# A change to a kernel

A Trainium2 kernel in raw Bass. Each change is traced through the code before it is run; then its result is given, and at the end why.

## The inputs

The reference program's inputs, by name, type and shape:

~~~text
x: float32 [8, 128, 256]
fside_S2_0: float32 [128]
ctx_2048: float32 [8, 128, 256]
L0_attn_Wq: float32 [256, 256]
L0_attn_Wk: float32 [256, 64]
L0_attn_Wv: float32 [256, 64]
L0_attn_Wo: float32 [256, 256]
L0_xattn_k: float32 [16, 256]
L0_ffn_w1: float32 [1024, 256]
L0_ffn_w2: float32 [1024, 256]
L0_ffn_w3: float32 [256, 1024]
~~~

## The kernel

This version passes the check below. Parts that the changes do not touch are left out, as marked.

~~~python
import concourse.bass as bass
import concourse.mybir as mybir
from contextlib import ExitStack
F32 = mybir.dt.float32
BF16 = mybir.dt.bfloat16
F16 = mybir.dt.float16
I8 = mybir.dt.int8
ALU = mybir.AluOpType
ACT = mybir.ActivationFunctionType
AX = mybir.AxisListType
P = 128
B = 8
C = 256
CK = C // P
NH, NKV, HD = 16, 4, 16
GRP = NH // NKV
QKW = (NH + NKV) * HD
QKVW = QKW + NKV * HD
PARTS = 6
AUG = 6
STK = PARTS * HD + AUG
VC = 32
NV = 5
NRING = 4
G, NI = 16, 8
U = 4
FF = 1024
FK = FF // P
QG = 64
QB = 127.0
LN_EPS = 1e-5
Q_EPS = 1e-5
X_LIFT, H_LIFT = 11, 8
T_COS, T_SIN, T_ID, T_MASK, T_AUG, T_SEL = 0, QKW, 2 * QKW, 2 * QKW + P, 2 * QKW + 2 * P, 2 * QKW + 2 * P + (NH + NKV) * AUG
T_END = T_SEL + NH
def at_step(stage, b, *which):
    if 0 <= b < B:
        stage(b, *which)
STATS_GROUPS = (slice(0, 1), slice(1, 2), slice(2, 4), slice(4, B))
def stats_group(b):
    return [n for n, seqs in enumerate(STATS_GROUPS) if seqs.start <= b < seqs.stop][0]
def decoder_layer(nc, x, ctx_t, skip, filt, wqkv, wo, w1t, w2t, w3t, table, out):
    with ExitStack() as stack:
        def sb(name, shape, dt=F32):
            return stack.enter_context(nc.sbuf_tensor(name, shape, dt))
        sems = {}
        def sem(name):
            if name not in sems:
                sems[name] = stack.enter_context(nc.semaphore(name))
            return sems[name]
        tab = sb("tab", [P, T_END])
        ident_bf = sb("ident_bf", [P, P], BF16)
        neg_ident_bf = sb("neg_ident_bf", [P, P], BF16)
        mask_bf = sb("mask_bf", [P, P], BF16)
        sel_bf = sb("sel_bf", [P, NH, P], BF16)
        blank = sb("blank", [P, 512], BF16)
        half_neg = sb("half_neg", [P, B])
        mean_ones = sb("mean_ones", [P, P])
        xs = sb("xs", [P, B, C])
        wqkv_s = sb("wqkv_s", [P, CK, QKVW])
        wo_s = sb("wo_s", [P, CK, C])
        st1 = sb("st1", [P, B, 6])
        mv1 = sb("mv1", [P, B, 2])
        ve1 = sb("ve1", [P, B])
        rs1 = sb("rs1", [P, B])
        xn = sb("xn", [P, 2, C])
        xnT = sb("xnT", [P, 2, CK, P])
        raw = sb("raw", [P, 2, QKVW])
        rot_a = sb("rot_a", [P, QKW])
        rot_b = sb("rot_b", [P, QKW])
        rot = sb("rot", [P, 2, QKW])
        rest = sb("rest", [P, 2, QKW])
        qk = [sb(f"qk{i}", [P, NH + NKV, STK], BF16) for i in range(2)]
        vaug = sb("vaug", [P, NV, NKV, VC])
        qT = sb("qT", [P, 2, NH, P], BF16)
        kT = sb("kT", [P, 2, NKV, P], BF16)
        nmax = sb("nmax", [P, 2, NH])
        nm_parts = sb("nm_parts", [P, 2, P], BF16)
        nmT = sb("nmT", [P, 2, P], BF16)
        pT = sb("pT", [P, 2, NH, P])
        pv = sb("pv", [P, 2, GRP, P])
        rl = sb("rl", [P, 2, NH])
        at = sb("at", [P, 2, C])
        atT = sb("atT", [P, 2, CK, P])
        st2 = sb("st2", [P, 2, 6])
        mv2 = sb("mv2", [P, 2, 2])
        ve2 = sb("ve2", [P, 2])
        rs2 = sb("rs2", [P, 2])
        vn = sb("vn", [P, 2, C])
        cT = sb("cT", [P, CK, B, P])
        skip_b = sb("skip_b", [P, P])
        skc = sb("skc", [P, CK, B, P])
        vT = sb("vT", [P, CK, B, P])
        wsk = sb("wsk", [P, CK, B, G])
        toep = sb("toep", [P, U, C])
        kv = sb("kv", [P, 2, CK, B, NI, NI])
        z = sb("z", [P, 2, CK, B, NI, NI])
        oT = sb("oT", [P, CK, B, P])
        w1f = sb("w1f", [P, CK, FF])
        w2f = sb("w2f", [P, CK, FF])
        w3f = sb("w3f", [P, FK, C])
        w1s = sb("w1s", [P, CK, FF], BF16)
        w2s = sb("w2s", [P, CK, FF], BF16)
        w3s = sb("w3s", [P, FK, C], BF16)
        asum = sb("asum", [P, 3])
        sw = sb("sw", [P, 3])
        NX, NF = C // QG, FF // QG
# ... lines 108 to 144 left out
        ring = stack.enter_context(nc.psum_tensor("ring", [P, NRING, 512], F32))
        pq = stack.enter_context(nc.psum_tensor("pq", [P, 2 * 512], BF16))
        pt = stack.enter_context(nc.psum_tensor("pt", [P, 512], F32))
        pproj = stack.enter_context(nc.psum_tensor("pproj", [P, 512], F32))
        pacc = stack.enter_context(nc.psum_tensor("pacc", [P, 512], F32))
        pt_bf = pt[:, :].bitcast(BF16)
        block = stack.enter_context(nc.Block())
        def split(t, n):
            return t.rearrange("p (g e) -> p g e", g=n)
        def repeat(t):
            return t[:, :].rearrange("p (o k) -> p o k", o=1).broadcast_to([P, GRP, P])
        def conv_bank(b):
            return ring[:, b, :] if b < NRING else pt
        def hidden_banks(b):
            return (ring[:, 0, :], ring[:, 1, :]) if b == B - 1 else (pq[:, :].bitcast(F32), pproj[:, :])
        def down_bank(b):
            return pt if b == B - 2 else pacc
        def over(t, n):
            return t.rearrange("p (g o) -> p g o", o=1).broadcast_to([P, t.shape[1], n])
        @block.sync
        def _(sp):
            sp.dma_start(xs[:, 0, :], x[0, :, :]).then_inc(sem("x_in0"), 16)
            sp.dma_start(wqkv_s[:, :, :], wqkv.rearrange("(k p) n -> p k n", p=P)).then_inc(sem("wqkv_in"), 16)
            sp.dma_start(xs[:, 1, :], x[1, :, :]).then_inc(sem("x_in1"), 16)
            sp.dma_start(xs[:, 2:B, :], x[2:B, :, :].rearrange("b p c -> p b c")).then_inc(sem("x_in2"), 16)
            sp.dma_start(wo_s[:, :, :], wo.rearrange("(k p) n -> p k n", p=P)).then_inc(sem("wo_in"), 16)
            sp.dma_start(skip_b[:, :], skip.rearrange("(o d) -> o d", o=1).broadcast_to([P, P])).then_inc(sem("skip_in"), 16)
            sp.dma_start(cT[:, :, :, :].rearrange("p k b d -> p k (b d)"),
                         ctx_t.rearrange("(k p) n -> p k n", p=P)).then_inc(sem("ctx_in"), 16)
            for name, w, dst in (("w1_in", w1t, w1f), ("w2_in", w2t, w2f), ("w3_in", w3t, w3f)):
                sp.dma_start(dst[:, :, :], w.rearrange("(k p) n -> p k n", p=P)).then_inc(sem(name), 16)
            for u in range(U):
                sp.dma_start(toep[:, u, :], filt[u, :, :]).then_inc(sem(f"toep_in{u}"), 16)
            with sp.Fori(1, G // U) as n:
                for u in range(U):
                    sp.wait_ge(sem("conv_done"), n * (CK * U) + CK * (u + 1 - U))
                    src = filt[bass.ds(n * U + u, 1), :, :].rearrange("o p c -> (o p) c")
                    sp.dma_start(toep[:, u, :], src).then_inc(sem(f"toep_in{u}"), 16)
            for b in range(B):
                sp.wait_ge(sem("out_ready"), b + 1)
                sp.dma_start(out[b, :, :], res[:, b % 2, :]).then_inc(sem(f"out_stored{b % 2}"), 16)
            for u in range(2):
                sp.wait_ge(sem(f"out_stored{u}"), 16 * B // 2)
        @block.tensor
        def _(pe):
            mm, tr = nc.tensor.matmul, nc.tensor.transpose
            def t_x(b):
                u = b % 2
                pe.wait_ge(sem("xn_ready"), b + 1)
                if b >= 1:
                    pe.wait_ge(sem("raw_ready"), b)
                if b >= 5:
                    pe.wait_ge(sem("at_ready"), b - 4)
                for k in range(CK):
                    last = tr(pproj[:, k * P:(k + 1) * P], xn[:, u, k * P:(k + 1) * P], ident)
                last.then_inc(sem("xnT_ps"), 1)
            owner = []
            def pt_owner(name, value):
                owner[:] = [(name, value)]
            def pt_free(e):
                for name, value in owner:
                    e.wait_ge(sem(name), value)
            def qkv(b):
                u = b % 2
                pe.wait_ge(sem("xnT_ready"), b + 1)
                if b == 0:
                    pe.wait_ge(sem("wqkv_in"), 16)
                for k in range(CK):
                    last = mm(pproj[:, 0:QKVW], xnT[:, u, k, :], wqkv_s[:, k, :], start=(k == 0), stop=(k == CK - 1))
                last.then_inc(sem("qkv_ps"), 1)
            def t_q(b, r):
                u = b % 2
                if r == 0:
                    pe.wait_ge(sem("k_hi_ready"), 2 * (b + 1))
                    pe.wait_ge(sem("k_mid_ready"), b + 1)
                    pe.wait_ge(sem("low_ready"), 2 * (b + 1))
                if b or r:
                    pe.wait_ge(sem(f"qT_ready{1 - r}"), b + r)
                for i in range(8):
                    last = tr(pq[0:STK, i * P:(i + 1) * P], qk[u][:, 8 * r + i, :], ident_bf[:, :])
                last.then_inc(sem("qT_ps"), 1)
            def t_k(b):
                u = b % 2
                pt_free(pe)
                for g in range(NKV):
                    last = tr(pt_bf[0:STK, g * P:(g + 1) * P], qk[u][:, NH + g, :], ident_bf[:, :])
                last.then_inc(sem("kT_ps"), 1)
                pt_owner("kT_ready", b + 1)
            def scores(b, r):
                u = b % 2
                pe.wait_ge(sem(f"qT_ready{r}"), b + 1)
                pe.wait_ge(sem("kT_ready"), b + 1)
                if b == 0 and r == 0:
                    pe.wait_ge(sem("consts_ready"), 3)
                if b >= 1:
                    pe.wait_ge(sem("exp_done"), 2 * (b - 1) + r + 1)
                for j in range(2):
                    g = 2 * r + j
                    bank = ring[:, g, :]
                    mm(bank, ident_bf[:, :], repeat(mask_bf), start=True, stop=False)
                    for i in range(GRP):
                        last = mm(bank[:, i * P:(i + 1) * P], qT[0:STK, u, g * GRP + i, :], kT[0:STK, u, g, :],
                                  start=False, stop=(i == GRP - 1))
                last.then_inc(sem("scores_ps"), 1)
            def t_m(b):
                u = b % 2
                pe.wait_ge(sem("nm_ready"), 2 * (b + 1))
                pt_free(pe)
                tr(pt_bf[:, 0:P], nm_parts[:, u, :], ident_bf[:, :]).then_inc(sem("nmT_ps"), 1)
                pt_owner("nmT_ready", b + 1)
            def scores_t(b, r):
                u = b % 2
                if r == 0:
                    pe.wait_ge(sem("nmT_ready"), b + 1)
                pe.wait_ge(sem("max_done"), 2 * b + r + 1)
                for j in range(2):
                    g = 2 * r + j
                    bank = ring[:, g, :]
                    mm(bank, mask_bf[:, :], repeat(ident_bf), start=True, stop=False)
                    mm(bank, kT[0:STK, u, g, :], qT[0:STK, u, g * GRP:(g + 1) * GRP, :], start=False, stop=False)
                    for i in range(GRP):
                        last = mm(bank[:, i * P:(i + 1) * P], sel_bf[:, g * GRP + i, :], nmT[:, u, :],
                                  start=False, stop=(i == GRP - 1))
                last.then_inc(sem("scoresT_ps"), 1)
            def values(b):
                u = b % 2
                pe.wait_ge(sem("vaug_ready"), b + 1)
                if b >= 1:
                    pe.wait_ge(sem("x2_ready"), b)
                pe.wait_ge(sem("exp_done"), 2 * (b + 1))
                for g in range(NKV):
                    last = mm(pacc[g * VC:(g + 1) * VC, :], vaug[:, b % NV, g, :],
                              pT[:, u, g * GRP:(g + 1) * GRP, :].rearrange("p i t -> p (i t)"), start=True, stop=True,
                              tile_position=(0, g * VC))
                last.then_inc(sem("values_ps"), 1)
            def t_p(b):
                pe.wait_ge(sem("pv_ready"), b + 1)
                pe.wait_ge(sem("raw_ready"), min(b + 5, B))
                for i in range(GRP):
                    last = tr(pproj[:, i * P:(i + 1) * P], pv[:, b % 2, i, :], ident)
                last.then_inc(sem("pvT_ps"), 1)
            def t_a(b):
                u = b % 2
                pe.wait_ge(sem("at_ready"), b + 1)
                for k in range(CK):
                    last = tr(pacc[:, k * P:(k + 1) * P], at[:, u, k * P:(k + 1) * P], ident)
                last.then_inc(sem("atT_ps"), 1)
            def project(b):
                u = b % 2
                pe.wait_ge(sem("atT_ready"), b + 1)
                if b == 0:
                    pe.wait_ge(sem("wo_in"), 16)
                for k in range(CK):
                    last = mm(pacc[:, 0:C], atT[:, u, k, :], wo_s[:, k, :], start=(k == 0), stop=(k == CK - 1))
                last.then_inc(sem("proj_ps"), 1)
            def t_v(b):
                u = b % 2
                pe.wait_ge(sem("vn_ready"), b + 1)
                pt_free(pe)
                for k in range(CK):
                    last = tr(pt[:, k * P:(k + 1) * P], vn[:, u, k * P:(k + 1) * P], ident)
                last.then_inc(sem("vT_ps"), 1)
                pt_owner("vT_ready", b + 1)
            def keep_warm(bank, n):
                for _ in range(n):
                    mm(bank, blank[:, 0:P], blank[:, :], start=True, stop=True)
            pe.wait_ge(sem("blank_ready"), 1)
            keep_warm(ring[:, 0, :], 12)
# ... lines 313 to 316 left out
            qkv(1)
            t_q(0, 0)
            t_k(0)
            t_q(0, 1)
            t_x(2)
            scores(0, 0)
            scores(0, 1)
            qkv(2)
            t_m(0)
            scores_t(0, 0)
            t_q(1, 0)
            t_k(1)
            scores_t(0, 1)
            t_x(3)
            t_q(1, 1)
            scores(1, 0)
            scores(1, 1)
            qkv(3)
            t_x(4)
            for s in range(1, B + 2):
                if s > 1:
                    at_step(scores, s, 1)
                at_step(project, s - 2)
                if s <= B:
                    at_step(t_v, s - 3)
                at_step(qkv, s + 3)
                at_step(t_m, s)
                at_step(values, s - 1)
                at_step(scores_t, s, 0)
                at_step(t_q, s + 1, 0)
                at_step(t_k, s + 1)
                at_step(t_p, s - 1)
                if s == B:
                    t_v(B - 2)
                at_step(scores_t, s, 1)
                at_step(t_q, s + 1, 1)
                at_step(t_x, s + 4)
                at_step(t_a, s - 1)
                at_step(scores, s + 1, 0)
            keep_warm(ring[:, 0, :], 14)
            t_v(B - 1)
            keep_warm(ring[:, 0, :], 4)
            pe.wait_ge(sem("exp_done"), 2 * B)
            def conv(n, u, later):
                pe.wait_ge(sem(f"toep_in{u}"), n * 16 + 16)
                pe.wait_ge(sem("kv_ready"), n * (CK * U) + CK * (u + 1))
                if later:
                    pe.wait_ge(sem("z_ready"), n * (CK * U) + CK * (u - 1))
                kvu = kv[:, u % 2, :, :, :, :].rearrange("p k b j i -> p k (b j i)")
                mm(ring[:, 2 * (u % 2) + 1, :], toep[:, u, P:C], kvu[:, 0, :], start=True, stop=False)
                mm(ring[:, 2 * (u % 2) + 1, :], toep[:, u, 0:P], kvu[:, 1, :], start=False, stop=True)\
                    .then_inc(sem("conv_done"), 1)
                mm(ring[:, 2 * (u % 2), :], toep[:, u, 0:P], kvu[:, 0, :], start=True, stop=True)\
                    .then_inc(sem("conv_done"), 1)
            for u in range(U):
                conv(0, u, u >= 2)
            pe.wait_ge(sem("asum_ready"), 3)
            pe.wait_ge(sem("ones_ready"), 1)
            pe.wait_ge(sem("x2_ready"), B)
            mm(pacc[:, 0:3], mean_ones[:, :], asum[:, :], start=True, stop=True).then_inc(sem("sw_ps"), 1)
            with pe.Fori(1, G // U) as n:
                for u in range(U):
                    conv(n, u, True)
            owner.clear()
            def t_o(b):
# ... lines 382 to 389 left out
                for part in (oT, skc):
                    for k in range(CK):
                        last = mm(conv_bank(b)[:, k * P:(k + 1) * P], part[:, k, b, :], ident, is_transpose=True,
                                  start=(n == 0), stop=(n >= CK), skip_group_check=True)
                        n += 1
                last.then_inc(sem("conv_ps"), 1)
            def t_xq(b):
                u = b % 2
                pe.wait_ge(sem("xq_ready"), b + 1)
                if b == 0:
                    pe.wait_ge(sem("vT_ready"), B)
                pt_free(pe)
                for k in range(CK):
                    last = mm(pt[:, k * P:(k + 1) * P], xq[:, u, k * P:(k + 1) * P], ident, is_transpose=True,
                              start=(k == 0), stop=(k == CK - 1))
                last.then_inc(sem("xqT_ps"), 1)
            def less_xhi(b):
                u = b % 2
                pe.wait_ge(sem("xhi_ready"), b + 1)
                mm(pt[:, 0:C], neg_ident_bf[:, :], xhi[:, u, :, :].rearrange("p k t -> p (k t)"), start=False, stop=True,
                   skip_group_check=True)\
                    .then_inc(sem("xlo_ps"), 1)
                pt_owner("xlo_ready", b + 1)
            def up(b, m):
                u = b % 2
                pe.wait_ge(sem("xlo_ready"), b + 1)
                if b == 0:
                    pe.wait_ge(sem("signs_ready"), 3)
                    pe.wait_ge(sem("x3_ready"), 2 * (m + 1))
                else:
                    pe.wait_ge(sem(("gate_ready", "hid_ready")[m]), b)
                w = (w1s, w2s)[m]
                for f in range(2):
                    n = 0
                    for part in (xhi, xlo):
                        for k in range(CK):
                            last = mm(ring[:, 2 * m + f, :], part[:, u, k, :], w[:, k, f * 512:(f + 1) * 512],
                                      start=(n == 0), stop=(n == 2 * CK - 1))
                            n += 1
                last.then_inc(sem(("gate_ps", "up_ps")[m]), 1)
            def t_h(b):
                u = b % 2
                pe.wait_ge(sem("hq_ready"), b + 1)
                if b == B - 1:
                    pe.wait_ge(sem("gate_ready"), B)
                elif b >= 1:
                    pe.wait_ge(sem("hlo_ready"), 2 * b)
                else:
                    pe.wait_ge(sem("qT_ready1"), B)
                    pe.wait_ge(sem("raw_ready"), B)
                for k in range(FK):
                    bank = hidden_banks(b)[k // 4]
                    last = mm(bank[:, (k % 4) * P:(k % 4 + 1) * P], hq[:, u, k * P:(k + 1) * P], ident,
                              is_transpose=True, start=(k % 4 == 0), stop=(k % 4 == 3))
                    if k % 4 == 3:
                        last.then_inc(sem("hT_ps"), 1)
            def less_hhi(b):
                u = b % 2
                for j in range(2):
                    pe.wait_ge(sem("hhi_ready"), 2 * b + j + 1)
                    mm(hidden_banks(b)[j], neg_ident_bf[:, :], hhi[:, u, 4 * j:4 * j + 4, :].rearrange("p k t -> p (k t)"),
                       start=False, stop=True, skip_group_check=True).then_inc(sem("hlo_ps"), 1)
            def down(b):
                u = b % 2
                if b == B - 2:
                    pe.wait_ge(sem("xlo_ready"), B)
                elif b >= 1:
                    pe.wait_ge(sem("out_ready"), min(b, B - 2))
                n = 0
                for j in range(2):
                    pe.wait_ge(sem("hlo_ready"), 2 * b + j + 1)
                    for part in (hhi, hlo):
                        for k in range(4 * j, 4 * j + 4):
                            last = mm(down_bank(b)[:, 0:C], part[:, u, k, :], w3s[:, k, :], start=(n == 0), stop=(n == 2 * FK - 1))
                            n += 1
                last.then_inc(sem("down_ps"), 1)
            pe.wait_ge(sem("sw_ready"), 2)
# ... lines 467 to 478 left out
                at_step(t_h, s - 2)
                at_step(up, s, 1)
                at_step(t_xq, s + 1)
                at_step(less_hhi, s - 2)
                at_step(less_xhi, s + 1)
                at_step(down, s - 2)
                at_step(t_o, s + 4)
        @block.scalar
        def _(act):
            copy = nc.scalar.copy
            act.dma_start(tab[:, :], table).then_inc(sem("table_in"), 16)
            def e_x(b):
                u = b % 2
                act.wait_ge(sem("xnT_ps"), b + 1)
                if b >= 2:
                    act.wait_ge(sem("qkv_ps"), b - 1)
                copy(xnT[:, u, :, :].rearrange("p k t -> p (k t)"), pproj[:, 0:C]).then_inc(sem("xnT_ready"), 1)
            def e_qkv(b):
                u = b % 2
                act.wait_ge(sem("qkv_ps"), b + 1)
                if b >= 2:
                    act.wait_ge(sem("rot_ready"), b - 1)
                    act.wait_ge(sem("vaug_ready"), b - 1)
                copy(raw[:, u, :], pproj[:, 0:QKVW]).then_inc(sem("raw_ready"), 1)
            def hi_parts(b):
                u = b % 2
                act.wait_ge(sem("rot_ready"), b + 1)
                if b == 0:
                    act.wait_ge(sem("aug_ready"), 2)
                if b >= 2:
                    act.wait_ge(sem("kT_ps"), b - 1)
                    act.wait_ge(sem("qT_ps"), 2 * (b - 1))
                q = split(rot[:, u, 0:NH * HD], NH)
                k = split(rot[:, u, NH * HD:QKW], NKV)
                dst = qk[u][:, 0:NH, 0:3 * HD].rearrange("p h (s d) -> p h s d", s=3)
                copy(dst, q.rearrange("p h (o d) -> p h o d", o=1).broadcast_to([P, NH, 3, HD])).then_inc(sem("hi_ready"), 1)
                kd = qk[u][:, NH:NH + NKV, :]
                copy(kd[:, :, 0:HD], k).then_inc(sem("hi_ready"), 1)
                copy(kd[:, :, 3 * HD:4 * HD], k).then_inc(sem("k_hi_ready"), 1)
                copy(kd[:, :, 5 * HD:6 * HD], k).then_inc(sem("k_hi_ready"), 1)
            def mids(b):
                u = b % 2
                act.wait_ge(sem("rest_ready"), b + 1)
                q = split(rest[:, u, 0:NH * HD], NH)
                k = split(rest[:, u, NH * HD:QKW], NKV)
                dst = qk[u][:, 0:NH, 3 * HD:5 * HD].rearrange("p h (s d) -> p h s d", s=2)
                copy(dst, q.rearrange("p h (o d) -> p h o d", o=1).broadcast_to([P, NH, 2, HD]))\
                    .then_inc(sem("mid_ready"), 1)
                kd = qk[u][:, NH:NH + NKV, :]
                copy(kd[:, :, HD:2 * HD], k).then_inc(sem("mid_ready"), 1)
                copy(kd[:, :, 4 * HD:5 * HD], k).then_inc(sem("k_mid_ready"), 1)
            def e_k(b):
                u = b % 2
                act.wait_ge(sem("kT_ps"), b + 1)
                if b >= 2:
                    act.wait_ge(sem("scoresT_ps"), 2 * (b - 1))
                copy(kT[0:STK, u, :, :].rearrange("p g t -> p (g t)"), pt_bf[0:STK, 0:NKV * P]).then_inc(sem("kT_ready"), 1)
            def e_m(b):
                u = b % 2
                act.wait_ge(sem("nmT_ps"), b + 1)
                if b >= 2:
                    act.wait_ge(sem("scoresT_ps"), 2 * (b - 1))
                copy(nmT[:, u, :], pt_bf[:, 0:P]).then_inc(sem("nmT_ready"), 1)
            def exps(b, r):
                u = b % 2
                act.wait_ge(sem("scoresT_ps"), 2 * b + r + 1)
                if b >= 2:
                    act.wait_ge(sem("values_ps"), b - 1)
                src = ring[:, 2 * r:2 * r + 2, :].rearrange("p g t -> p (g t)")
                nc.scalar.activation(pT[:, u, 8 * r:8 * r + 8, :].rearrange("p h t -> p (h t)"), src, ACT.Exp)\
                    .then_inc(sem("exp_done"), 1)
            def e_pv(b):
                act.wait_ge(sem("values_ps"), b + 1)
                if b >= 2:
                    act.wait_ge(sem("pvT_ps"), b - 1)
                copy(pv[:, b % 2, :, :].rearrange("p i t -> p (i t)"), pacc[:, :]).then_inc(sem("pv_ready"), 1)
            def e_a(b):
                u = b % 2
                act.wait_ge(sem("atT_ps"), b + 1)
                if b >= 2:
                    act.wait_ge(sem("proj_ps"), b - 1)
                copy(atT[:, u, :, :].rearrange("p k t -> p (k t)"), pacc[:, 0:C]).then_inc(sem("atT_ready"), 1)
            def e_v(b):
                act.wait_ge(sem("vT_ps"), b + 1)
                copy(vT[:, :, b, :], pt[:, 0:C].rearrange("p (k t) -> p k t", k=CK)).then_inc(sem("vT_ready"), 1)
            e_x(0)
            e_qkv(0)
            e_x(1)
            hi_parts(0)
            mids(0)
            e_qkv(1)
            e_k(0)
            e_x(2)
            hi_parts(1)
            mids(1)
            e_qkv(2)
            e_m(0)
            exps(0, 0)
            e_k(1)
            exps(0, 1)
            e_x(3)
            hi_parts(2)
            e_qkv(3)
            for s in range(1, B + 2):
                at_step(e_x, s + 3)
                at_step(mids, s + 1)
                at_step(hi_parts, s + 2)
                if s <= B:
                    at_step(e_v, s - 3)
                at_step(e_m, s)
                at_step(e_qkv, s + 3)
                at_step(e_pv, s - 1)
                if s == B:
                    e_v(B - 2)
                at_step(exps, s, 0)
                at_step(e_k, s + 1)
                if s == B - 1:
                    e_a(s - 1)
                at_step(exps, s, 1)
                if s != B - 1:
                    at_step(e_a, s - 1)
            e_v(B - 1)
            for n, (name, src, dst) in enumerate((("w1_in", w1f, w1s), ("w2_in", w2f, w2s), ("w3_in", w3f, w3s))):
                act.wait_ge(sem(name), 16)
                if n:
                    act.wait_ge(sem("asum_ready"), n)
                flat = src[:, :, :].rearrange("p k n -> p (k n)")
                nc.scalar.activation(wabs[:, :], flat, ACT.Abs, accum_out=asum[:, n:n + 1]).then_inc(sem("asum_ready"), 1)
                nc.scalar.activation(dst[:, :, :].rearrange("p k n -> p (k n)"), flat, ACT.Sign).then_inc(sem("signs_ready"), 1)
            def e_xq(b):
                u = b % 2
                act.wait_ge(sem("xqT_ps"), b + 1)
                if b >= 2:
                    act.wait_ge(sem("up_ps"), b - 1)
                copy(xhi[:, u, :, :].rearrange("p k t -> p (k t)"), pt[:, 0:C]).then_inc(sem("xhi_ready"), 1)
            def silu(b):
                u = b % 2
                act.wait_ge(sem("gate_ps"), b + 1)
                if b == 0:
                    act.wait_ge(sem("sw_ready"), 2)
                if b >= 2:
                    act.wait_ge(sem("hid_ready"), b - 1)
                nc.scalar.activation(gate[:, u, :], ring[:, 0:2, :].rearrange("p g t -> p (g t)"), ACT.Silu,
                                     scale=sw[:, 0:1]).then_inc(sem("gate_ready"), 1)
            def round_h(b):
                u = b % 2
                act.wait_ge(sem("hscaled"), b + 1)
                if b >= 2:
                    act.wait_ge(sem("hq_ready"), b - 1)
                copy(hi8[:, u, :], hv[:, u, :]).then_inc(sem("hround_ready"), 1)
            def e_h(b, j):
                u = b % 2
                act.wait_ge(sem("hT_ps"), 2 * b + j + 1)
                if b >= 2:
                    act.wait_ge(sem("down_ps"), b - 1)
                src = hidden_banks(b)[j]
                copy(hhi[:, u, 4 * j:4 * j + 4, :].rearrange("p k t -> p (k t)"), src).then_inc(sem("hhi_ready"), 1)
            def low_x(b):
                u = b % 2
                act.wait_ge(sem("xlo_ps"), b + 1)
                copy(xlo[:, u, :, :].rearrange("p k t -> p (k t)"), pt[:, 0:C]).then_inc(sem("xlo_ready"), 1)
            def low_h(b, j):
                u = b % 2
                act.wait_ge(sem("hlo_ps"), 2 * b + j + 1)
                src = hidden_banks(b)[j]
                copy(hlo[:, u, 4 * j:4 * j + 4, :].rearrange("p k t -> p (k t)"), src).then_inc(sem("hlo_ready"), 1)
            def norm3(b):
                u = b % 2
                act.wait_ge(sem("nb3_ready"), b + 1)
                if b >= 2:
                    act.wait_ge(sem("xq_ready"), b - 1)
                nc.scalar.activation(x3n[:, u, :], xs[:, b, :], ACT.Identity, bias=nb3[:, u:u + 1], scale=rs3[:, u:u + 1])\
                    .then_inc(sem("x3n_ready"), 1)
# ... lines 652 to 668 left out
        def _(v):
            V = nc.vector
            tt, ts = V.tensor_tensor, V.tensor_scalar
            def wait(name, value):
                v.wait_ge(sem(name), value)
            def stats1(b):
                wait(f"x_in{min(b, 2)}", 16)
                V.bn_stats(st1[:, b, :], xs[:, b, :]).then_inc(sem("st1_ready"), 1)
                wait("st1_ready", b + 1)
                V.bn_aggr(mv1[:, b, :], st1[:, b, :]).then_inc(sem("mv1_ready"), 1)
                wait("mv1_ready", b + 1)
                ts(ve1[:, b:b + 1], mv1[:, b, 1:2], LN_EPS, None, ALU.add).then_inc(sem("ve1_ready"), 1)
            def stats1_group(n):
                seqs = STATS_GROUPS[n]
                wait("x_in2", 16)
                for b in range(seqs.start, seqs.stop):
                    V.bn_stats(st1[:, b, :], xs[:, b, :]).then_inc(sem("st1_ready"), 1)
                for b in range(seqs.start, seqs.stop):
                    wait("st1_ready", b + 1)
                    V.bn_aggr(mv1[:, b, :], st1[:, b, :]).then_inc(sem("mv1_ready"), 1)
                wait("mv1_ready", seqs.stop)
                ts(ve1[:, seqs], mv1[:, seqs, 1], LN_EPS, None, ALU.add).then_inc(sem("ve1_ready"), 1)
            def norm1(b):
                u = b % 2
                wait("rs1_ready", stats_group(b) + 1)
                if b >= 2:
                    wait("xnT_ps", b - 1)
                ts(xn[:, u, :], xs[:, b, :], mv1[:, b, 0:1], rs1[:, b:b + 1], ALU.subtract, ALU.mult)\
                    .then_inc(sem("xn_ready"), 1)
            def first_cosines():
                wait("raw_ready", 1)
                tt(rot_a[:, :], raw[:, 0, 0:QKW], tab[:, T_COS:T_COS + QKW], ALU.mult).then_inc(sem("first_cos"), 1)
            def rope(b):
                u = b % 2
                if b == 0:
                    wait("first_cos", 1)
                else:
                    wait("cos_terms", b)
                wait("sin_terms", 2 * (b + 1))
                if b >= 2:
                    wait("hi_ready", 2 * (b - 1))
                    wait("k_hi_ready", 2 * (b - 1))
                tt(rot[:, u, :], rot_a[:, :], rot_b[:, :], ALU.add).then_inc(sem("rot_ready"), 1)
            def rests(b):
                u = b % 2
                wait("hi_ready", 2 * (b + 1))
                tt(split(rest[:, u, :], NH + NKV), split(rot[:, u, :], NH + NKV), qk[u][:, :, 0:HD], ALU.subtract)\
                    .then_inc(sem("rest_ready"), 1)
            def lows(b):
                u = b % 2
                wait("mid_ready", 2 * (b + 1))
                r = split(rest[:, u, :], NH + NKV)
                tt(qk[u][:, 0:NH, 5 * HD:6 * HD], r[:, 0:NH, :], qk[u][:, 0:NH, 3 * HD:4 * HD], ALU.subtract)\
                    .then_inc(sem("low_ready"), 1)
                tt(qk[u][:, NH:NH + NKV, 2 * HD:3 * HD], r[:, NH:NH + NKV, :], qk[u][:, NH:NH + NKV, HD:2 * HD],
                   ALU.subtract).then_inc(sem("low_ready"), 1)
            def e_q(b, r):
                u = b % 2
                wait("qT_ps", 2 * b + r + 1)
                if b >= 2:
                    wait("scoresT_ps", 2 * (b - 1))
                V.tensor_copy(qT[0:STK, u, 8 * r:8 * r + 8, :].rearrange("p h t -> p (h t)"), pq[0:STK, :])\
                    .then_inc(sem(f"qT_ready{r}"), 1)
            def maxima(b, r):
                u = b % 2
# ... lines 734 to 736 left out
                V.tensor_reduce(nmax[:, u, 8 * r:8 * r + 8],
                                ring[:, 2 * r:2 * r + 2, :].rearrange("p g (i k) -> p (g i) k", i=GRP),
                                AX.X, ALU.max, negate=True).then_inc(sem("max_done"), 1)
                if r == 0:
                    return
# ... lines 742 to 749 left out
            def normalise(b):
                u = b % 2
                wait("pvT_ps", b + 1)
                parts = pproj[:, :].rearrange("p (i g c) -> p i g c", i=GRP, g=NKV)
                rlv = rl[:, u, :].rearrange("p (i g) -> p i g", i=GRP)
                V.reciprocal(rlv, parts[:, :, :, HD]).then_inc(sem("rl_ready"), 1)
                wait("rl_ready", b + 1)
                if b >= 2:
                    wait("atT_ps", b - 1)
                tt(at[:, u, :].rearrange("p (g i d) -> p i g d", g=NKV, i=GRP), parts[:, :, :, 0:HD],
                   rl[:, u, :].rearrange("p (i g o) -> p i g o", i=GRP, o=1).broadcast_to([P, GRP, NKV, HD]), ALU.mult)\
                    .then_inc(sem("at_ready"), 1)
            def residual2(b):
                u = b % 2
                wait("proj_ps", b + 1)
                tt(xs[:, b, :], pacc[:, 0:C], xs[:, b, :], ALU.add).then_inc(sem("x2_ready"), 1)
                wait("x2_ready", b + 1)
                V.bn_stats(st2[:, u, :], xs[:, b, :]).then_inc(sem("st2_ready"), 1)
                wait("st2_ready", b + 1)
                V.bn_aggr(mv2[:, u, :], st2[:, u, :]).then_inc(sem("mv2_ready"), 1)
                wait("mv2_ready", b + 1)
                ts(ve2[:, u:u + 1], mv2[:, u, 1:2], LN_EPS, None, ALU.add).then_inc(sem("ve2_ready"), 1)
            def norm2(b):
                u = b % 2
                wait("rs2_ready", b + 1)
                if b >= 2:
                    wait("vT_ps", b - 1)
                ts(vn[:, u, :], xs[:, b, :], mv2[:, u, 0:1], rs2[:, u:u + 1], ALU.subtract, ALU.mult)\
                    .then_inc(sem("vn_ready"), 1)
            V.memset(blank[:, :], 0.0).then_inc(sem("blank_ready"), 1)
            stats1(0)
            norm1(0)
            wait("table_in", 16)
            V.tensor_copy(ident_bf[:, :], ident).then_inc(sem("consts_ready"), 1)
            stats1(1)
            aug = split(tab[:, T_AUG:T_AUG + (NH + NKV) * AUG], NH + NKV)
            for u in range(2):
                V.tensor_copy(qk[u][:, :, PARTS * HD:STK], aug).then_inc(sem("aug_ready"), 1)
            norm1(1)
            V.tensor_copy(mask_bf[:, :], tab[:, T_MASK:T_MASK + P]).then_inc(sem("consts_ready"), 1)
            V.tensor_copy(sel_bf[:, :, :], over(tab[:, T_SEL:T_SEL + NH], P)).then_inc(sem("consts_ready"), 1)
            ts(neg_ident_bf[:, :], ident, -1.0, None, ALU.mult).then_inc(sem("neg_ready"), 1)
            first_cosines()
            rope(0)
            stats1_group(2)
            rests(0)
            norm1(2)
            lows(0)
            e_q(0, 0)
            e_q(0, 1)
            rope(1)
            maxima(0, 0)
            rests(1)
            norm1(3)
            maxima(0, 1)
            lows(1)
            stats1_group(3)
            rope(2)
            e_q(1, 0)
            norm1(4)
            e_q(1, 1)
            maxima(1, 0)
            maxima(1, 1)
            rests(2)
            norm1(5)
            rope(3)
            for s in range(1, B + 2):
                if s > 1:
                    at_step(maxima, s, 1)
                at_step(residual2, s - 2)
                at_step(lows, s + 1)
                at_step(norm1, s + 5)
                at_step(rests, s + 2)
                at_step(rope, s + 3)
                if s == B:
                    norm2(B - 2)
                at_step(e_q, s + 1, 0)
                at_step(normalise, s - 1)
                if s != B:
                    at_step(norm2, s - 2)
                at_step(e_q, s + 1, 1)
                at_step(maxima, s + 1, 0)
            def skip_sums(seqs):
                wait("skv_ready", seqs.stop)
                for k in range(CK):
                    V.tensor_reduce(wsk[:, k, seqs, :], skc[:, k, seqs, :].rearrange("p b (g i) -> p b g i", i=NI),
                                    AX.X, ALU.add).then_inc(sem("wsk_ready"), 1)
            skip_sums(slice(0, B - 1))
            skip_sums(slice(B - 1, B))
            def gate_and_sum(n, u):
                chans = bass.ds(n * (U * NI) + u * NI, NI)
                order = (1, 0)
                for i, k in enumerate(order):
                    wait("conv_done", n * (CK * U) + (CK * u + i + 1))
                    y = ring[:, 2 * (u % 2) + k, :].rearrange("p (b j i) -> p b j i", b=B, j=NI)
                    ci = cT[:, k, :, chans].rearrange("p b (o i) -> p b o i", o=1).broadcast_to([P, B, NI, NI])
                    tt(z[:, u % 2, k, :, :, :], y, ci, ALU.mult).then_inc(sem("z_ready"), 1)
                for i, k in enumerate(order):
                    wait("z_ready", n * (CK * U) + (CK * u + i + 1))
                    V.tensor_reduce(oT[:, k, :, chans], z[:, u % 2, k, :, :, :],
                                    AX.X, ALU.add).then_inc(sem("oT_ready"), 1)
            for u in range(U):
                gate_and_sum(0, u)
            wait("sw_ps", 1)
            ts(sw[:, 0:2], pacc[:, 0:2], 2.0 ** -X_LIFT, None, ALU.mult).then_inc(sem("sw_ready"), 1)
            ts(sw[:, 2:3], pacc[:, 2:3], 2.0 ** -H_LIFT, None, ALU.mult).then_inc(sem("sw_ready"), 1)
            with v.Fori(1, G // U) as n:
                for u in range(U):
                    gate_and_sum(n, u)
            def residual3(b):
                u = b % 2
                wait("conv_ps", b + 1)
                tt(xs[:, b, :], conv_bank(b)[:, 0:C], xs[:, b, :], ALU.add).then_inc(sem("x3_ready"), 1)
                wait("x3_ready", b + 1)
                V.bn_stats(st3[:, u, :], xs[:, b, :]).then_inc(sem("st3_ready"), 1)
                wait("st3_ready", b + 1)
                if b >= 2:
                    wait("nb3_ready", b - 1)
                V.bn_aggr(mv3[:, u, :], st3[:, u, :]).then_inc(sem("mv3_ready"), 1)
            def scales_x(b):
                u = b % 2
                wait("x3n_ready", b + 1)
                if b >= 2:
                    wait("xq_ready", b - 1)
                scales(xam, xrc, xsc, x3n, NX, "x", b, Q_EPS)
                wait("x_rc", b + 1)
                tt(split(xv[:, u, :], NX), split(x3n[:, u, :], NX), over(xrc[:, u, :], QG), ALU.mult)\
                    .then_inc(sem("xscaled"), 1)
            def scales(am, rc, sc, src, groups, name, b, eps):
                u = b % 2
                V.tensor_reduce(am[:, u, :], split(src[:, u, :], groups), AX.X, ALU.max, apply_absolute_value=True)\
                    .then_inc(sem(name + "_amax"), 1)
                wait(name + "_amax", b + 1)
                ts(sc[:, u, :], am[:, u, :], eps, 1.0 / QB, ALU.max, ALU.mult).then_inc(sem(name + "_sc"), 1)
                wait(name + "_sc", b + 1)
                V.reciprocal(rc[:, u, :], sc[:, u, :]).then_inc(sem(name + "_rc"), 1)
# ... lines 886 to 898 left out
            def dequant_x(b):
                u = b % 2
                wait("xscaled", b + 1)
                wait("xsc_up_ready", b + 1)
                if b >= 2:
                    wait("xqT_ps", b - 1)
                V.scalar_tensor_tensor(split(xq[:, u, :], NX), split(xv[:, u, :], NX), -QB, over(xsc_up[:, u, :], QG),
                                       ALU.max, ALU.mult).then_inc(sem("xq_ready"), 1)
            def scale_last():
                u = (B - 1) % 2
                wait("h_rc", B)
                tt(split(hi8[:, u, :], NF), split(hid[:, u, :], NF), over(hrc[:, u, :], QG), ALU.mult)\
                    .then_inc(sem("last_round"), 1)
            def dequant_h(b):
                u = b % 2
                if b == B - 1:
                    wait("last_round", 1)
                else:
                    wait("hround_ready", b + 1)
                wait("hrel_ready", b + 1)
                if b >= 2:
                    wait("hT_ps", 2 * (b - 1))
                V.scalar_tensor_tensor(split(hq[:, u, :], NF), split(hi8[:, u, :], NF), -QB, over(hrel[:, u, :], QG),
                                       ALU.max, ALU.mult).then_inc(sem("hq_ready"), 1)
            def result(b):
                u = b % 2
                wait("down_ps", b + 1)
                wait("hout_ready", b + 1)
                if b >= 2:
                    wait(f"out_stored{u}", 16 * (b // 2))
                V.scalar_tensor_tensor(res[:, u, :], down_bank(b)[:, 0:C], hout[:, b:b + 1], xs[:, b, :], ALU.mult, ALU.add)\
                    .then_inc(sem("out_ready"), 1)
# ... lines 931 to 954 left out
        def _(gp):
            Q = nc.gpsimd
# ... lines 957 to 967 left out
            def rsqrt1(n):
                gp.wait_ge(sem("ve1_ready"), n + 1)
                which = STATS_GROUPS[n]
                Q.tensor_tensor(rs1[:, which], ve1[:, which], half_neg[:, which], ALU.pow).then_inc(sem("rs1_ready"), 1)
            def v_copy(b):
                gp.wait_ge(sem("raw_ready"), b + 1)
                if b == 0:
                    gp.wait_ge(sem("vaug_ones"), 2)
                if b >= NV:
                    gp.wait_ge(sem("values_ps"), b - NV + 1)
                Q.tensor_copy(vaug[:, b % NV, :, 0:HD], split(raw[:, b % 2, QKW:QKVW], NKV)).then_inc(sem("vaug_ready"), 1)
            def terms(b):
                u = b % 2
# ... lines 981 to 993 left out
            def skip_sum(b):
                if b == 0:
                    gp.wait_ge(sem("ctx_in"), 16)
                    gp.wait_ge(sem("skip_in"), 16)
                Q.tensor_tensor(skc[:, :, b, :], cT[:, :, b, :],
                                skip_b[:, :].rearrange("p (o d) -> p o d", o=1).broadcast_to([P, CK, P]),
                                ALU.mult).then_inc(sem("skc_ready"), 1)
                gp.wait_ge(sem("vT_ready"), b + 1)
                gp.wait_ge(sem("skc_ready"), b + 1)
                Q.tensor_tensor(skc[:, :, b, :], skc[:, :, b, :], vT[:, :, b, :], ALU.mult).then_inc(sem("skv_ready"), 1)
            def rsqrt2(b):
                u = b % 2
                gp.wait_ge(sem("ve2_ready"), b + 1)
                if b >= 2:
                    gp.wait_ge(sem("vn_ready"), b - 1)
                Q.tensor_tensor(rs2[:, u:u + 1], ve2[:, u:u + 1], half_neg[:, 0:1], ALU.pow).then_inc(sem("rs2_ready"), 1)
# ... lines 1010 to 1026 left out
            def products(n, u, k, seqs, name):
                ch = bass.ds(n * (U * NI) + u * NI, NI)
                shape = [P, seqs.stop - seqs.start, NI, NI]
                vi = vT[:, k, seqs, ch].rearrange("p b (o i) -> p b o i", o=1).broadcast_to(shape)
                cj = cT[:, k, seqs, ch].rearrange("p b (j o) -> p b j o", o=1).broadcast_to(shape)
                Q.tensor_tensor(kv[:, u % 2, k, seqs, :, :], vi, cj, ALU.mult).then_inc(sem(name), 1)
            def group_products(n, u):
                gp.wait_ge(sem("conv_done"), n * (CK * U) + CK * (u - 1))
                for k in range(CK):
                    products(n, u, k, slice(0, B), "kv_ready")
            def skip_share(n, u):
                ch = bass.ds(n * (U * NI) + u * NI, NI)
                for k in range(CK):
                    Q.tensor_tensor(skc[:, k, :, ch], cT[:, k, :, ch],
                                    wsk[:, k, :, bass.ds(n * U + u, 1)].broadcast_to([P, B, NI]), ALU.mult)\
                        .then_inc(sem("skip_ready"), 1)
# ... lines 1043 to 1075 left out
            def scale_h(b):
                u = b % 2
                gp.wait_ge(sem("h_rc"), b + 1)
                if b >= 2:
                    gp.wait_ge(sem("hround_ready"), b - 1)
                Q.tensor_tensor(split(hv[:, u, :], NF), split(hid[:, u, :], NF), over(hrc[:, u, :], QG), ALU.mult)\
                    .then_inc(sem("hscaled"), 1)
            def lift_x(b):
                u = b % 2
                gp.wait_ge(sem("x_sc"), b + 1)
                if b >= 2:
                    gp.wait_ge(sem("xq_ready"), b - 1)
                Q.tensor_tensor(xsc_up[:, u, :], xsc[:, u, :], x_lift[:, :].broadcast_to([P, NX]), ALU.mult)\
                    .then_inc(sem("xsc_up_ready"), 1)
# ... lines 1090 to 1112 left out
def _tables(np):
# ... lines 1114 to 1117 left out
    t = np.zeros((P, T_END), np.float32)
    for h in range(NH + NKV):
        f = np.float32(HD ** -0.5 if h < NH else 1.0)
        c = T_COS + h * HD
        t[:, c:c + half], t[:, c + half:c + HD] = cos * f, cos * f
# ... lines 1123 to 1127 left out
    def parts(a):
        out, rest = [], a.astype(np.float32)
        for _ in range(3):
            bits = rest.view(np.uint32)
            hi = ((bits + np.uint32(0x7FFF) + ((bits >> np.uint32(16)) & np.uint32(1))) & np.uint32(0xFFFF0000)).view(np.float32)
            out.append(hi)
            rest = (rest - hi).astype(np.float32)
        return out
    slopes = np.power(np.float32(2.0), -8.0 * np.arange(1, NH + 1, dtype=np.float32) / NH).astype(np.float32)
    centred = (pos - P // 2).astype(np.float32)
    aug = t[:, T_AUG:T_AUG + (NH + NKV) * AUG].reshape(P, NH + NKV, AUG)
    aug = np.zeros((P, NH + NKV, AUG), np.float32)
    for h in range(NH):
        aug[:, h, 0:3] = np.array([p[0] for p in parts(slopes[h:h + 1])], np.float32)
        aug[:, h, 3:6] = np.stack(parts(-slopes[h] * centred), axis=1)
    aug[:, NH:, 0:3] = centred[:, None, None]
    aug[:, NH:, 3:6] = 1.0
    t[:, T_AUG:T_AUG + (NH + NKV) * AUG] = aug.reshape(P, -1)
    for r in range(2 * NH):
        t[r, T_SEL + r % NH] = 1.0
    return t
def kernel(x, fside_S2_0, ctx_2048, L0_attn_Wq, L0_attn_Wk, L0_attn_Wv, L0_attn_Wo, L0_xattn_k,
# ... lines 1150 to 1167 left out
    aps = {n: nc.dram_tensor(n, a.shape, F32, kind="ExternalInput").ap() for n, a in arrays.items()}
    out = nc.dram_tensor("out", (B, P, C), F32, kind="ExternalOutput").ap()
# ... lines 1170 to 1173 left out
~~~

## The check

Each version is built for the chip and then run in the instruction-level simulator with its race detector on. The run must end, and the outputs must be finite and agree with the reference within bounds. A version can fail by a data race, a semaphore race, a deadlock, NaN or inf, wrong values, a read of memory that it has not written, or a refusal by the build. The simulator fills memory that was never written with NaN and refuses most reads of bytes that still belong to an earlier tile.

## Change 1, to the kernel above

~~~diff
--- before.py
+++ after.py
@@ -70,10 +70,10 @@
         rot_b = sb("rot_b", [P, QKW])
         rot = sb("rot", [P, 2, QKW])
         rest = sb("rest", [P, 2, QKW])
-        qk = [sb(f"qk{i}", [P, NH + NKV, STK], BF16) for i in range(2)]
+        qk = [sb(f"qk{i}", [P, NH + NKV, P], BF16) for i in range(2)]
         vaug = sb("vaug", [P, NV, NKV, VC])
-        qT = sb("qT", [P, 2, NH, P], BF16)
-        kT = sb("kT", [P, 2, NKV, P], BF16)
+        qkT = sb("qkT", [P, 2, NH + NKV, P], BF16)
+        qT, kT = qkT[:, :, 0:NH, :], qkT[:, :, NH:, :]
         nmax = sb("nmax", [P, 2, NH])
         nm_parts = sb("nm_parts", [P, 2, P], BF16)
         nmT = sb("nmT", [P, 2, P], BF16)
@@ -175,6 +175,13 @@
                 sp.dma_start(dst[:, :, :], w.rearrange("(k p) n -> p k n", p=P)).then_inc(sem(name), 16)
             for u in range(U):
                 sp.dma_start(toep[:, u, :], filt[u, :, :]).then_inc(sem(f"toep_in{u}"), 16)
+            for b in range(2, B):
+                sp.wait_ge(sem("k_hi_ready"), 2 * (b + 1))
+                sp.wait_ge(sem("k_mid_ready"), b + 1)
+                sp.wait_ge(sem("low_ready"), 2 * (b + 1))
+                sp.wait_ge(sem("scoresT_ps"), 2 * (b - 1))
+                sp.dma_start(qkT[:, b % 2, :, :], qk[b % 2][:, :, :].rearrange("p h c -> p (h c)"), transpose=True)\
+                    .then_inc(sem("qkT_in"), 16)
             with sp.Fori(1, G // U) as n:
                 for u in range(U):
                     sp.wait_ge(sem("conv_done"), n * (CK * U) + CK * (u + 1 - U))
@@ -221,19 +228,22 @@
                 if b or r:
                     pe.wait_ge(sem(f"qT_ready{1 - r}"), b + r)
                 for i in range(8):
-                    last = tr(pq[0:STK, i * P:(i + 1) * P], qk[u][:, 8 * r + i, :], ident_bf[:, :])
+                    last = tr(pq[0:STK, i * P:(i + 1) * P], qk[u][:, 8 * r + i, 0:STK], ident_bf[:, :])
                 last.then_inc(sem("qT_ps"), 1)
             def t_k(b):
                 u = b % 2
                 pt_free(pe)
                 for g in range(NKV):
-                    last = tr(pt_bf[0:STK, g * P:(g + 1) * P], qk[u][:, NH + g, :], ident_bf[:, :])
+                    last = tr(pt_bf[0:STK, g * P:(g + 1) * P], qk[u][:, NH + g, 0:STK], ident_bf[:, :])
                 last.then_inc(sem("kT_ps"), 1)
                 pt_owner("kT_ready", b + 1)
             def scores(b, r):
                 u = b % 2
-                pe.wait_ge(sem(f"qT_ready{r}"), b + 1)
-                pe.wait_ge(sem("kT_ready"), b + 1)
+                if b < 2:
+                    pe.wait_ge(sem(f"qT_ready{r}"), b + 1)
+                    pe.wait_ge(sem("kT_ready"), b + 1)
+                else:
+                    pe.wait_ge(sem("qkT_in"), 16 * (b - 1))
                 if b == 0 and r == 0:
                     pe.wait_ge(sem("consts_ready"), 3)
                 if b >= 1:
@@ -343,13 +353,10 @@
                 at_step(t_m, s)
                 at_step(values, s - 1)
                 at_step(scores_t, s, 0)
-                at_step(t_q, s + 1, 0)
-                at_step(t_k, s + 1)
                 at_step(t_p, s - 1)
                 if s == B:
                     t_v(B - 2)
                 at_step(scores_t, s, 1)
-                at_step(t_q, s + 1, 1)
                 at_step(t_x, s + 4)
                 at_step(t_a, s - 1)
                 at_step(scores, s + 1, 0)
@@ -435,7 +442,6 @@
                 elif b >= 1:
                     pe.wait_ge(sem("hlo_ready"), 2 * b)
                 else:
-                    pe.wait_ge(sem("qT_ready1"), B)
                     pe.wait_ge(sem("raw_ready"), B)
                 for k in range(FK):
                     bank = hidden_banks(b)[k // 4]
@@ -504,10 +510,12 @@
                 u = b % 2
                 act.wait_ge(sem("rot_ready"), b + 1)
                 if b == 0:
-                    act.wait_ge(sem("aug_ready"), 2)
-                if b >= 2:
+                    act.wait_ge(sem("aug_ready"), 4)
+                if 2 <= b < 4:
                     act.wait_ge(sem("kT_ps"), b - 1)
                     act.wait_ge(sem("qT_ps"), 2 * (b - 1))
+                if b >= 4:
+                    act.wait_ge(sem("qkT_in"), 16 * (b - 3))
                 q = split(rot[:, u, 0:NH * HD], NH)
                 k = split(rot[:, u, NH * HD:QKW], NKV)
                 dst = qk[u][:, 0:NH, 0:3 * HD].rearrange("p h (s d) -> p h s d", s=3)
@@ -579,19 +587,19 @@
             e_x(3)
             hi_parts(2)
             e_qkv(3)
+            mids(2)
             for s in range(1, B + 2):
                 at_step(e_x, s + 3)
-                at_step(mids, s + 1)
                 at_step(hi_parts, s + 2)
                 if s <= B:
                     at_step(e_v, s - 3)
                 at_step(e_m, s)
                 at_step(e_qkv, s + 3)
+                at_step(mids, s + 2)
                 at_step(e_pv, s - 1)
                 if s == B:
                     e_v(B - 2)
                 at_step(exps, s, 0)
-                at_step(e_k, s + 1)
                 if s == B - 1:
                     e_a(s - 1)
                 at_step(exps, s, 1)
@@ -785,6 +793,7 @@
             aug = split(tab[:, T_AUG:T_AUG + (NH + NKV) * AUG], NH + NKV)
             for u in range(2):
                 V.tensor_copy(qk[u][:, :, PARTS * HD:STK], aug).then_inc(sem("aug_ready"), 1)
+                V.memset(qk[u][:, :, STK:], 0.0).then_inc(sem("aug_ready"), 1)
             norm1(1)
             V.tensor_copy(mask_bf[:, :], tab[:, T_MASK:T_MASK + P]).then_inc(sem("consts_ready"), 1)
             V.tensor_copy(sel_bf[:, :, :], over(tab[:, T_SEL:T_SEL + NH], P)).then_inc(sem("consts_ready"), 1)
@@ -813,21 +822,20 @@
             rests(2)
             norm1(5)
             rope(3)
+            lows(2)
             for s in range(1, B + 2):
                 if s > 1:
                     at_step(maxima, s, 1)
                 at_step(residual2, s - 2)
-                at_step(lows, s + 1)
+                at_step(rests, s + 2)
                 at_step(norm1, s + 5)
-                at_step(rests, s + 2)
                 at_step(rope, s + 3)
                 if s == B:
                     norm2(B - 2)
-                at_step(e_q, s + 1, 0)
                 at_step(normalise, s - 1)
+                at_step(lows, s + 2)
                 if s != B:
                     at_step(norm2, s - 2)
-                at_step(e_q, s + 1, 1)
                 at_step(maxima, s + 1, 0)
             def skip_sums(seqs):
                 wait("skv_ready", seqs.stop)
~~~

### Trace

1. Hunks in order.
   - Buffers: `qk` rows widen from STK = 102 to 128 columns. One `qkT` [P, 2, 20, P] replaces `qT` and `kT`, which become views of it.
   - Sync queue: for b = 2..7, four waits, then a transposing DMA from `qk[b % 2]` into `qkT[:, b % 2]` that adds 16 to `qkT_in`.
   - PE: `t_q` and `t_k` slice 0:STK. `scores` waits `qkT_in` for b >= 2. The loop loses `t_q` and `t_k`. `t_h(0)` loses `qT_ready1`.
   - ACT: `hi_parts` waits `aug_ready` 4, or `qkT_in` for b >= 4. `mids` runs one sequence earlier. `e_k` leaves the loop.
   - DVE: a memset of the padding; `rests` and `lows` move; `e_q` leaves the loop.

2. Who writes the widened `qk`? Columns 0:96 come from `hi_parts`, `mids` and `lows`, 96:102 from the `aug` copy, and 102:128 from `V.memset(qk[u][:, :, STK:], 0.0)`. Copy and memset for two slots give four increments, matching `aug_ready` 4 in `hi_parts(0)`. Every later `qk` writer follows from that wait, so the DMA reads no unwritten byte. Growth is 26 × 20 × 2 = 1040 bytes per slot, 2080 per partition. The total cannot be formed because allocations are left out, and the growth is small.

3. Is the transpose legal? The source is [128, 2560] bf16 in SBUF. The destination is 20 blocks of 128 columns in SBUF, issued from SP. The Trainium skill's DMA page asks for HWDGE, a 2-byte dtype, partitions in multiples of 16, an SBUF destination and 32-byte alignment. Slot strides are 5120 bytes, and only one queue transposes. Block h of the result holds head h transposed: 0:16 are queries and 16:20 keys, as the views say. No printed line contradicts legality.

4. Are all source bytes landed when DMA b starts? `k_hi_ready` 2(b+1) covers both late key copies and `k_mid_ready` b+1 the last key middle. `low_ready` 2(b+1) covers `lows(b)`, which waited `mid_ready` 2(b+1); `mids` waited `rest_ready`, and `rests` waited `hi_ready` 2(b+1). The chain covers the query parts too.

5. Is the destination slot free? DMA 2 waits `scoresT_ps` 2, given by `scores_t(0, 1)`; DMA 7 waits 12, given by `scores_t(5, 1)`. These are the last readers of the same slot. The writes of `e_q` and `e_k` for b = 0, 1 precede those matmuls through `qT_ready` and `kT_ready`. Closed.

6. Is `qk` overwritten too early? `hi_parts(2)` and `hi_parts(3)` wait `kT_ps` 1, 2 and `qT_ps` 2, 4, all given before the loop. `hi_parts(4)` waits `qkT_in` 16, meant to be DMA 2; `hi_parts(7)` waits 64, meant to be DMA 5. The counts are right if each total stands for those particular DMAs.

7. Does the reordering deadlock? At s = 1, DVE runs `rests(3)`, `rope(4)`, `normalise(0)`, `lows(3)`. ACT gives `hi_parts(3)`, then `e_m(1)`, `e_qkv(4)`, `mids(3)`, `e_pv(0)`. `mids(3)` needs `rests(3)`, which precedes `normalise(0)`; `normalise(0)` needs `t_p(0)`, hence `e_pv(0)`. `lows(3)` finds `mid_ready` 8. No cycle. Before the loop, `lows(2)` needs `mids(2)`, which follows `e_qkv(3)`; PE's `qkv(3)` needs only `e_x(3)`. At s = 1, `scores(2, 0)` needs DMA 2, which needs `lows(2)` and `scores_t(0, 1)`, both earlier. At s = 6, `scores(7, 0)` needs DMA 7, which needs `lows(7)` at s = 5 and `scores_t(5, 1)`. SP has no wait ahead of the new loop, and the toeplitz loop comes after it. Closed.

8. Do removed waits leave PSUM open? `t_h(0)` writes `pq`, last read by `e_q(1, 1)`. PE already waited `qT_ready1` 2 in `scores(1, 1)`. For `pt`, `t_k(1)` leaves owner `kT_ready` 2, which `t_m(1)` waits. Both close. `scores_t` needs no own `qkT_in` wait, since `scores(b)` on the same queue has already met one.

9. Which increments can meet `qkT_in` 16 in `scores(2, 0)`? All six DMAs add to this one semaphore. Can DMA 3 be issued while DMA 2 is in flight? DMA 3 waits:
   - `k_hi_ready` 8 from `hi_parts(3)`, whose own waits are `rot_ready` 4, `kT_ps` 2 and `qT_ps` 4, none tied to DMA 2;
   - `k_mid_ready` 4 and `low_ready` 8 from `mids(3)` and `lows(3)`, which depend on step 7's work;
   - `scoresT_ps` 4 from `scores_t(1, 1)`, which PE issues before `scores(2, 0)`.
   
   No item waits for DMA 2's completion, and SP itself never waits `qkT_in`.

10. Does sharing the SP queue order the two? The Trainium skill's DMA page says a DMA's 16 increments come from engines that finish independently, that completion is not FIFO per issuing engine, and that two DMAs in flight on one semaphore can pass a wait before the first has landed. Thus 16 may be reached with some parts from DMA 2 and some from DMA 3.

11. Middle and last trips. DMA b+1 needs `hi_parts(b+1)`, which waits `qkT_in` 16(b-2), meaning DMA b-1 and not DMA b, and `scores_t(b-1, 1)`, which precedes `scores(b, 0)`. At b = 4, DMA 5 requires only DMA 3. At b = 6, DMA 7 requires only DMA 5. So two may always overlap, and both the `scores` waits and the `hi_parts` waits are ambiguous. The other reused DMA semaphores, `toep_in{u}` and `out_stored{u}`, are split by slot, with a consumer wait before each slot is reissued.

12. Weighing. Transpose layout, slot reuse, PSUM and queue order close on the printed lines. The shared `qkT_in` does not: its first wait at b = 2 admits increments of DMA 2 and DMA 3, with no order between them. The actual run might finish DMA 2 well before `scores_t(1, 1)`, leaving values right, but a detector that looks at ordering should object. A data race on `qkT` or `qk` is only the consequence of that ambiguous wait. The forecast is a semaphore race.

Verdict before the run: it fails with a semaphore race (chance of passing: 23 in 100).

### Result

The version failed with a semaphore race.

~~~text
SemaphoreRace: SP (I-75) increments semaphore 118:qkT_in from 16 to 32 and is not ordered after PE (I-394)'s wait for it >= 16, which can be met by SP (I-70) (incremented it to 16) and also by this update: on hardware the wait may pass after either.
~~~

## Trying a fix

Steps 9 to 11 found it: SP's I-70 is DMA 2, I-75 is DMA 3, and PE's I-394 is the `scores(2, 0)` wait for 16. Steps 9 to 11 suggest a repair that separates neighbouring DMAs; `qkT_in0` and `qkT_in1`, waited also in `hi_parts`, keep both overlaps.

~~~diff
--- before.py
+++ after.py
@@ -182,5 +182,5 @@
                 sp.wait_ge(sem("scoresT_ps"), 2 * (b - 1))
                 sp.dma_start(qkT[:, b % 2, :, :], qk[b % 2][:, :, :].rearrange("p h c -> p (h c)"), transpose=True)\
-                    .then_inc(sem("qkT_in"), 16)
+                    .then_inc(sem(f"qkT_in{b % 2}"), 16)
             with sp.Fori(1, G // U) as n:
                 for u in range(U):
@@ -244,5 +244,5 @@
                     pe.wait_ge(sem("kT_ready"), b + 1)
                 else:
-                    pe.wait_ge(sem("qkT_in"), 16 * (b - 1))
+                    pe.wait_ge(sem(f"qkT_in{u}"), 16 * (b // 2))
                 if b == 0 and r == 0:
                     pe.wait_ge(sem("consts_ready"), 3)
@@ -516,5 +516,5 @@
                     act.wait_ge(sem("qT_ps"), 2 * (b - 1))
                 if b >= 4:
-                    act.wait_ge(sem("qkT_in"), 16 * (b - 3))
+                    act.wait_ge(sem(f"qkT_in{u}"), 16 * (b // 2 - 1))
                 q = split(rot[:, u, 0:NH * HD], NH)
                 k = split(rot[:, u, NH * HD:QKW], NKV)
~~~

DMA b+2 waits `scores_t(b, 1)`, behind both `scores(b)` waits, and `hi_parts(b+2)`, behind the ACT wait for DMA b. Each parity therefore has one DMA outstanding. The totals are 16, 32 and 48 for b = 2, 4, 6 and for 3, 5, 7; ACT waits for 16 or 32. One more semaphore is a small risk. A wrong transpose layout or a fault in the left-out lines could still show, but the printed orderings close. Chance of passing: 85 in 100.

The patched version passed the check.

The run confirms that splitting by parity cures the fault. It tests the PE and ACT waits only together and was not made on a chip. Neighbouring DMAs may still overlap; only one more semaphore is spent. `hi_parts` is mended too, and no further place shows. The cause says "I-394 is the `scores(2, 0)` wait"; `scores(2, 1)`, later on the same queue, also waits for 16.

## Why change 1 failed

When several DMAs add to one semaphore, an increment that a wait did not count is safe only when ordered after the wait or after the increments counted. The message and the Trainium skill's DMA page support this: on a chip, `scores` could read stale `qkT`. Before the change, `qT_ready0` and `qT_ready1` were each raised by DVE alone and `kT_ready` by ACT alone, whose increments come in order.

The trace in hindsight. Step 9 decided it by listing DMA 3's waits, and step 10 supplied the DMA page's rule.

Step 11 overreaches: "both the `scores` waits and the `hi_parts` waits are ambiguous". For b = 7 the `scores` wait is 16 × 6 = 96, the sum of all six DMAs, with none later to meet it; `scores(2)` to `scores(6)` are ambiguous.

The patched version keeps the transpose layout, padding, reordering and dropped waits, so its pass supports steps 2 to 8 for the simulator only, apart from step 6's `qkT_in` totals, which the patch replaced. Step 12's "leaving values right" was a guess that the failing run did not test.

To carry over. When several DMAs add to one semaphore, check for each wait whether a DMA that it does not count can be issued both before that wait has passed and before the counted DMAs have completed. Issue from the same queue does not order their completions.
